# A change to a kernel

A Trainium2 kernel in raw Bass. Each change is traced through the code before it is run; then its result is given, and at the end why.

## The inputs

From the reference program:

~~~python
kernel_name = 'mk_recurrent_d1_jaxref_r2_96d178'
~~~

The reference program's inputs, by name, type and shape:

~~~text
L0_attn_x: float32 [8, 1024, 512]
L0_attn_local_qkv_w: float32 [512, 384]
L0_attn_sparse_qkv_w: float32 [512, 384]
L0_attn_memory_bank: float32 [64, 128]
L0_attn_memory_proj_w: float32 [512, 128]
L0_attn_mem_out_w: float32 [256, 128]
L0_attn_mem_out_b: float32 [128]
L0_attn_pred_in_w: float32 [512, 128]
L0_attn_pred_in_b: float32 [128]
L0_attn_pred1_w: float32 [128, 256]
L0_attn_pred1_b: float32 [256]
L0_attn_pred2_w: float32 [256, 128]
L0_attn_pred2_b: float32 [128]
L0_attn_warboss_w: float32 [512, 512]
L0_attn_warboss_b: float32 [512]
L0_ffn_w1: float32 [512, 2048]
L0_ffn_b1: float32 [2048]
L0_ffn_w2: float32 [2048, 512]
L0_ffn_b2: float32 [512]
~~~

## The kernel

This version passes the check below. Parts that the changes do not touch are left out, as marked.

~~~python
from contextlib import ExitStack
from dataclasses import dataclass
import concourse.bass as bass
from concourse import mybir
F32 = mybir.dt.float32
F32R = mybir.dt.float32r
I32 = mybir.dt.int32
ALU = mybir.AluOpType
ACT = mybir.ActivationFunctionType
AX_X = mybir.AxisListType.X
P = 128
B, S, D = 8, 1024, 512
HD, MEM = 128, 64
WIDTH = 2048
KT = D // P
HALF = 512
TILES = S // P
HTILES = HALF // P
CH = WIDTH // P
TOPK = max(1, int(S * 0.1))
ROUNDS = (TOPK + 7) // 8
ROUNDS_S = (TOPK // 2 + 7) // 8
STEPS = 2 + (2 * ROUNDS - 1) + (2 * ROUNDS_S - 1) + 2
SCALE = HD ** -0.5
EPS = 1e-5
LOWEST, HIGHEST = -3.0e38, 3.0e38
RSQRT_SEED = float(0x5F3759DF)
NEWTON = 3
WARM = 60
MP, PI, QL, QS, KL, KS, VL, VS = range(8)
JOBS = ["mp", "pi", "ql", "ms", "p1a", "p1b", "qs", "kl", "wt", "ks", "p2",
        "tr0", "tr1", "tr2", "tr3", "mo", "v01", "v23"]
FIRST_JOBS = ["mp", "pi", "ql", "ms", "p1a", "p1b", "qs", "kl", "ks", "v01", "wt", "tr0", "p2", "tr1", "mo", "tr2",
              "tr3", "v23"]
BANKS = 6
HALVES = 2 * B
LAST = HALVES - 1
U_KS, U_KL, U_VL, U_VS = 0, 2, 4, 6
T_QL, T_QS, T_MEM, T_PRED = range(4)
def jobs(n):
    return FIRST_JOBS if n == 0 else JOBS
ORDER = [(n, name) for n in range(HALVES) for name in jobs(n) if n < LAST or name[:2] != "tr"]
PLACE = {job: KT + i for i, job in enumerate(ORDER)}
OF_PLACE = {p: job for job, p in PLACE.items()}
def product(nc, out, w_hi, w_lo, x_hi, x_lo, first, last):
    nc.tensor.matmul(out, w_hi, x_hi, start=first, stop=False)
    nc.tensor.matmul(out, w_hi, x_lo, start=False, stop=False)
    return nc.tensor.matmul(out, w_lo, x_hi, start=False, stop=last)
def build(nc, x, w, out):
    xnT_d = nc.dram_tensor("xnT_scratch", [2 * B, P, KT, 2, HALF], F32)
    kv_d = nc.dram_tensor("kv_scratch", [B, P, 8, 2, HALF], F32)
    tile_d = nc.dram_tensor("tile_scratch", [B * TILES, P, 2, 4, P], F32)
    ffn_d = nc.dram_tensor("ffn_scratch", [CH, P, 2, 2, D], F32)
    with ExitStack() as outer:
        def sb(name, shape, dt):
            return outer.enter_context(nc.sbuf_tensor(name, shape, dt))
        def sem(name):
            return outer.enter_context(nc.semaphore(name))
        ident = sb("ident", [P, P], F32)
        ww_hi = sb("ww_hi", [P, KT, D], F32R)
        with nc.sbuf_tensor("ww_raw", [P, KT, D], F32) as ww_raw:
# ... lines 62 to 68 left out
        with nc.sbuf_tensor("ffn", [P, 2, 2, D], F32R) as ffn:
            pass
        shared = Shared(
# ... lines 72 to 74 left out
            scores=outer.enter_context(nc.psum_tensor("scores", [P, S], F32)),
# ... lines 76 to 81 left out
        first = stage1(nc, outer, x, w, xnT_d, kv_d, tile_d, ffn_d, shared)
# ... lines 83 to 85 left out
            def _(sp):
                first.sync(sp)
                second.sync(sp)
            @block.gpsimd
            def _(pool):
                first.gpsimd(pool)
                second.gpsimd(pool)
            @block.scalar
            def _(act):
                first.scalar(act)
                second.scalar(act)
            @block.vector
            def _(dve):
                first.vector(dve)
                second.vector(dve)
            @block.tensor
            def _(pe):
                first.tensor(pe)
                second.tensor(pe)
# ... lines 105 to 112 left out
class Shared:
# ... lines 114 to 134 left out
    kv_st: object
    tiles_st: object
    ks_first: object
    kl_first: object
# ... lines 139 to 156 left out
    def sc(self):
        return self.early[:, 0, :]
    def larger(self):
        return self.early[:, 1, 0:S // 2]
    def smaller(self):
        return self.early[:, 1, S // 2:S]
    def prob(self, i):
        return self.early[:, 2 + i, :]
    def top_l(self):
        return self.ranks[:, 0:8 * ROUNDS]
    def top_s(self):
        return self.ranks[:, 104:105 + 8 * ROUNDS_S]
    def ranked(self):
        return self.ranks[:, 168:169 + 8 * ROUNDS_S]
    def scalars(self):
        kth, nms, mxl, nml = (self.ranks[:, 232:233], self.ranks[:, 234:236], self.ranks[:, 236:237],
                              self.ranks[:, 238:239])
        return kth, nms, mxl, nml, self.ranks[:, 240:242], self.ranks[:, 242:244]
HI, LOW = 0, 1
W1, W2 = 0, 1
def stage1(nc, outer, x, w, xnT_d, kv_d, tile_d, ffn_d, shared):
# ... lines 178 to 180 left out
    scores = shared.scores
    kv_st, tiles_st = shared.kv_st, shared.tiles_st
    XP, PIN, WT = range(3)
    LO = ["xp", "pin", "gelu", "wt"]
    LOW_OF = {"mp": "xp", "pi": "pin", "wt": "wt"}
    KV_SLOT = {"ks": 0, "kl": 1}
    SM_LOADS, BIAS_LOADS = 4, 5
    MIXING_AT, MIXING_BEHIND = (2, 3, 4, 5), "v23"
    FFN_AT = {True: "ks", False: "qs"}
    CONSTS = 3
    with ExitStack() as ctx:
        def sb(name, shape, dt):
            return ctx.enter_context(nc.sbuf_tensor(name, shape, dt))
        def sem(name):
            return outer.enter_context(nc.semaphore(name))
        kv_out = sb("kv_out", [P, 4, 2, HALF], F32R)
        tiles_out = sb("tiles_out", [P, HTILES, 2, 4, P], F32R)
        wp_hi = sb("wp_hi", [P, KT, 8 * P], F32R)
        wp_lo = sb("wp_lo", [P, KT, 8 * P], F32R)
# ... lines 200 to 215 left out
        we = sb("we", [P, HTILES, 2, MEM], F32)
        wp = tiles_out[:, :, :, :, :].rearrange("p t i s n -> p t (i s n)").bitcast(F32)
        ffn = shared.ffn
        small = shared.small
# ... lines 220 to 226 left out
        ps = ctx.enter_context(nc.psum_tensor("ps1", [P, BANKS, 512], F32))
        mp_in = sem("mp_in")
        w_in = [sem(f"w_in{k}") for k in range(KT)]
        ww_in = sem("ww_in")
        sm_in = sem("sm_in")
        bias_in = sem("bias_in")
        rows_in = sem("rows_in")
        ffn_in = sem("ffn_in")
        ffn_h = sem("ffn_h")
        ffn_l = sem("ffn_l")
        ffn_st = sem("ffn_st")
        kv_l = sem("kv1_l")
        tiles_l = sem("tiles_l")
        consts = sem("consts")
        w_h = sem("w_h")
        w_split = sem("w_split")
        sm_split = sem("sm_split")
        bkT_ps = sem("bkT_ps")
        bkT_out = sem("bkT_out")
        bkT_split = sem("bkT_split")
        bm_ps = sem("bm_ps")
        bm_out = sem("bm_out")
        bm_split = sem("bm_split")
        x_in = sem("x_in")
        x0_in = [sem(f"x0_in{t}") for t in range(HTILES)]
# ... lines 252 to 267 left out
        def done(n, name):
            return PLACE[n, name] + 1
        def bank(n, name):
            return PLACE[n, name] % BANKS
        def bank_free(n, name):
            p = PLACE[n, name]
            return p - BANKS + 1 if p >= BANKS else None
        def lo(n, name):
            return n * len(LO) + LO.index(name) + 1
        def first(n):
            return n == 0
        def sync(sp):
# ... lines 280 to 290 left out
            def column(name):
                return w[name].rearrange("(p a) -> p a", a=1)
# ... lines 293 to 305 left out
            sp.dma_start(half_bias[:, :], w["warboss_b"].partition_broadcast(P)).then_inc(rows_in, 16)
            sp.dma_start(shared.ww_raw[:, :, :], w["warboss_w"].rearrange("(k p) n -> p k n", p=P)).then_inc(ww_in, 16)
            def load_ffn(chunk):
                raw = ffn[:, :, LOW, :].bitcast(F32)
                sp.dma_start(raw[:, W1, :].rearrange("p (k n) -> p k n", n=P),
                             w["w1"].rearrange("(k p) n -> p k n", p=P)[:, :, bass.ds(chunk * P, P)])\
                    .then_inc(ffn_in, 16)
                sp.dma_start(raw[:, W2, :], w["w2"].rearrange("(c p) n -> p c n", p=P)
                             [:, bass.ds(chunk, 1), :].rearrange("p c n -> p (c n)")).then_inc(ffn_in, 16)
            load_ffn(0)
            def first_tile():
                sp.wait_ge(kv_st, 32 * (LAST - 2))
                sp.wait_ge(tiles_st, 16 * (LAST - 2))
                sp.dma_start(shared.tl0[:, :, :, :].bitcast(F32).rearrange("p i s n -> p (i s n)"),
                             tile_d[0, :, :, :, :].rearrange("p i s n -> p (i s n)")).then_inc(shared.tl0_first, 16)
                sp.dma_start(shared.ks[:, :, :, :].bitcast(F32).rearrange("p u s n -> p (u s n)"),
                             kv_d[0, :, U_KS:U_KS + 2, :, :].rearrange("p u s n -> p (u s n)"))\
                    .then_inc(shared.ks_first, 16)
            def first_local():
                sp.dma_start(shared.kl[:, :, :, :].bitcast(F32).rearrange("p u s n -> p (u s n)"),
                             kv_d[0, :, U_KL:U_KL + 2, :, :].rearrange("p u s n -> p (u s n)"))\
                    .then_inc(shared.kl_first, 16)
            def first_slot():
                sp.wait_ge(job_done, done(LAST - 1, "v23"))
                sp.wait_ge(xnT_st, 16 * LAST)
                sp.dma_start(xnT[:, 0, :, :, :].bitcast(F32).rearrange("p k s n -> p (k s n)"),
                             xnT_d[0, :, :, :, :].rearrange("p k s n -> p (k s n)")).then_inc(shared.xnT_first, 16)
                sp.dma_start(shared.tl1[:, :, :, :].bitcast(F32).rearrange("p i s n -> p (i s n)"),
                             tile_d[1, :, :, :, :].rearrange("p i s n -> p (i s n)")).then_inc(shared.tl1_first, 16)
                sp.dma_start(shared.w10[:, :, :].bitcast(F32).rearrange("p s n -> p (s n)"),
                             ffn_d[0, :, W1, :, :].rearrange("p s n -> p (s n)")).then_inc(shared.w10_first, 16)
                sp.dma_start(shared.w12[:, :, :].bitcast(F32).rearrange("p s n -> p (s n)"),
                             ffn_d[2, :, W1, :, :].rearrange("p s n -> p (s n)")).then_inc(shared.w12_first, 16)
            def first_ffn():
                for to, of, ready in ((shared.w11[:, :, :], ffn_d[1, :, W1, :, :], shared.w11_first),
                                      (shared.w20[:, :, :], ffn_d[0, :, W2, :, :], shared.w20_first)):
                    sp.dma_start(to.bitcast(F32).rearrange("p s n -> p (s n)"),
                                 of.rearrange("p s n -> p (s n)")).then_inc(ready, 16)
            def steps(b):
                for hh in range(2):
                    n = 2 * b + hh
                    def load_half():
                        sp.wait_ge(xn_ready, n + 2)
                        sp.dma_start(xin[:, :, :],
                                     x[bass.ds(b + 1, 1), hh * HALF:(hh + 1) * HALF, :]
                                     .rearrange("a (t p) d -> p (a t) d", p=P)).then_inc(x_in, 16)
                    if n < LAST - 1:
                        load_half()
                    if n == LAST:
                        first_slot()
                    sp.wait_ge(xlo_ready, KT * (n + 1))
                    sp.dma_start(xnT_d[bass.ds(n, 1), :, :, :, :].rearrange("a p k s n -> p (a k s) n"),
                                 xnT[:, hh, :, :, :].bitcast(F32).rearrange("p k s n -> p (k s) n")).then_inc(xnT_st, 16)
                    def store_kv(first_slot):
                        own = slice(first_slot, first_slot + 2)
                        sp.dma_start(kv_d[bass.ds(b, 1), :, :, :, :]
                                     .rearrange("a p (u h) s n -> p (a u) h (s n)", h=2)[:, own, hh, :],
                                     kv_out[:, own, :, :].bitcast(F32).rearrange("p u s n -> p u (s n)")).then_inc(kv_st, 16)
                    if n == LAST - 2:
                        first_tile()
                    if n == LAST - 1:
                        first_local()
                    def store_ffn():
                        sp.wait_ge(ffn_l, n + 1)
                        sp.dma_start(ffn_d[bass.ds(n, 1), :, :, :, :].rearrange("a p i s n -> p (a i s n)"),
                                     ffn[:, :, :, :].bitcast(F32).rearrange("p i s n -> p (i s n)")).then_inc(ffn_st, 16)
                    if not first(n):
                        store_ffn()
                    sp.wait_ge(kv_l, 4 * n + 2)
                    store_kv(0)
                    def store_tiles():
                        sp.wait_ge(tiles_l, 4 * n + 4)
                        sp.dma_start(tile_d[bass.ds(n * HTILES, HTILES), :, :, :, :]
                                     .rearrange("t p i s n -> p t (i s n)"),
                                     tiles_out[:, :, :, :, :].bitcast(F32).rearrange("p t i s n -> p t (i s n)"))\
                            .then_inc(tiles_st, 16)
                    if first(n):
                        store_ffn()
                        store_tiles()
                    sp.wait_ge(ffn_st, 16 * n + 16)
                    if n < LAST:
                        load_ffn(n + 1)
                    else:
                        first_ffn()
                    if not first(n):
                        store_tiles()
                    sp.wait_ge(kv_l, 4 * n + 4)
                    store_kv(2)
            for b in range(B):
                steps(b)
            sp.wait_ge(xnT_st, 16 * 2 * B)
        def gpsimd(pool):
            pool.memset(sm[MEM:P, 6, :], 0.0).then_inc(consts, 1)
            pool.wait_ge(consts, 1)
            pool.memset(ident[:, :], 0.0).then_inc(consts, 1)
            pool.wait_ge(consts, 2)
            pool.affine_select(out=ident[:, :], in_=ident[:, :], compare_op=ALU.not_equal, fill=1.0,
                               base=0, pattern=[[-1, P]], channel_multiplier=1).then_inc(consts, 1)
            def left(value, hi, ready):
                pool.tensor_tensor(value, value.bitcast(F32), hi.bitcast(F32), ALU.subtract).then_inc(ready, 1)
            def steps(b):
                for hh in range(2):
                    n = 2 * b + hh
                    slots = {"ql": T_QL, "qs": T_QS, "kl": "kl", "ks": "ks", "p2": T_PRED, "mo": T_MEM,
                             "v01": 0, "v23": 1}
                    for name in (name for name in jobs(n) if name in slots):
                        slot = slots[name]
                        pool.wait_ge(bank_read, done(n, name))
                        if name in ("kl", "ks"):
                            left(kv_out[:, KV_SLOT[name], LOW, :], kv_out[:, KV_SLOT[name], HI, :], kv_l)
                        elif name in ("v01", "v23"):
                            c = slice(2 * P * slot, 2 * P * (slot + 1))
                            left(kv_out[:, 2:4, LOW, c], kv_out[:, 2:4, HI, c], kv_l)
                        else:
                            left(tiles_out[:, :, LOW, slot, :], tiles_out[:, :, HI, slot, :], tiles_l)
                        if name == FFN_AT[first(n)]:
                            pool.wait_ge(ffn_h, n + 1)
                            left(ffn[:, :, LOW, :], ffn[:, :, HI, :], ffn_l)
            for b in range(B):
                steps(b)
        def scalar(act):
            def weights(k):
                act.wait_ge(w_in[k], 32)
                nc.scalar.activation(wp_hi[:, k, 2 * P:8 * P], wp[:, k, 2 * P:8 * P], ACT.Copy).then_inc(w_h, 1)
            def tokens(k):
                act.wait_ge(job_done, k + 1)
                nc.scalar.activation(xnT[:, 0, k, HI, :], ps[:, k, :], ACT.Copy).then_inc(bank_read, 1)
            for t in (1, 3):
                act.dma_start(xin[:, t, :], x[0, t * P:(t + 1) * P, :]).then_inc(x0_in[t], 16)
# ... lines 435 to 443 left out
            def steps(b):
                for hh in range(2):
                    n = 2 * b + hh
                    for name in jobs(n):
# ... lines 448 to 459 left out
                            for t in range(HTILES):
                                last = nc.scalar.activation(we[:, t, 0, :], mscore[:, t, :], ACT.Exp,
                                                            bias=nmx[:, t:t + 1], accum_out=esum[:, t:t + 1])
                        elif name in ("p1a", "p1b"):
                            c = int(name == "p1b")
                            last = nc.scalar.activation(gelu[:, c, :], src, ACT.Gelu, bias=b_p1[:, c:c + 1])
                        elif name in ("ql", "qs", "p2", "mo"):
                            if name == "ql":
                                if first(n):
                                    act.wait_ge(w_first, 1)
                                    act.wait_ge(w_split, 5)
                                else:
                                    act.wait_ge(tiles_st, 16 * n)
                            slot = {"ql": T_QL, "qs": T_QS, "p2": T_PRED, "mo": T_MEM}[name]
                            value = tiles_out[:, :, LOW, slot, :].bitcast(F32)
                            high = tiles_out[:, :, HI, slot, :]
                            src = src.rearrange("p (t n) -> p t n", n=P)
                            if name in ("p2", "mo"):
                                bias = b_p2 if name == "p2" else b_mo
                                nc.scalar.activation(value, src, ACT.Identity, bias=bias[:, :])
                                last = nc.scalar.activation(high, src, ACT.Identity, bias=bias[:, :])
                            else:
                                nc.scalar.activation(value, src, ACT.Copy)
                                last = nc.scalar.activation(high, src, ACT.Copy)
                        elif name in ("kl", "ks"):
                            if name == "kl":
                                if not first(n):
                                    act.wait_ge(kv_st, 32 * n)
                            nc.scalar.activation(kv_out[:, KV_SLOT[name], LOW, :].bitcast(F32), src, ACT.Copy)
                            last = nc.scalar.activation(kv_out[:, KV_SLOT[name], HI, :], src, ACT.Copy)
                        elif name in ("v01", "v23"):
                            c = slice(2 * P * int(name == "v23"), 2 * P * int(name == "v23") + 2 * P)
                            src = src.rearrange("p (t h n) -> p t h n", t=2, h=2)
                            nc.scalar.activation(kv_out[:, 2:4, LOW, c].bitcast(F32)
                                                 .rearrange("p h (t n) -> p t h n", n=P), src, ACT.Copy)
                            last = nc.scalar.activation(kv_out[:, 2:4, HI, c]
                                                        .rearrange("p h (t n) -> p t h n", n=P), src, ACT.Copy)
                        else:
                            k = int(name[2])
                            if k == 0:
                                act.wait_ge(xlo_ready, KT * (n + 1))
                                if not first(n):
                                    act.wait_ge(xnT_st, 16 * n)
                            last = nc.scalar.activation(xnT[:, 1 - hh, k, HI, :], src, ACT.Copy)
                        last.then_inc(bank_read, 1)
                        if (n, name) == (0, "mp"):
# ... lines 506 to 514 left out
                        if name == MIXING_BEHIND and n in MIXING_AT:
                            k = MIXING_AT.index(n)
                            act.wait_ge(ww_in, 16)
                            nc.scalar.activation(ww_hi[:, k, :], shared.ww_raw[:, k, :], ACT.Copy).then_inc(ww_h, 1)
                        if (n, name) == (LAST - 1, "qs"):
                            act.wait_ge(shared.ss_done, 1)
                            nc.scalar.activation(shared.sc(), scores[:, :], ACT.Copy, scale=SCALE)\
                                .then_inc(shared.sc_ready, 1)
                        if (n, name) == (LAST, "pi"):
                            act.wait_ge(shared.nml_ready, 1)
                            nc.scalar.activation(shared.prob(0), scores[:, :], ACT.Exp, bias=nml[:, :], scale=SCALE,
                                                 accum_out=sums[:, 0:1]).then_inc(shared.el_ready, 1)
                            act.wait_ge(shared.nms_ready, 1)
                            nc.scalar.activation(shared.prob(1), shared.sc(), ACT.Exp, bias=nms[:, 0:1])\
                                .then_inc(shared.es_ready, 1)
                        if (n, name) == (LAST, "mo"):
                            act.wait_ge(shared.invl_ready, 1)
                            nc.scalar.activation(shared.prob(0), shared.prob(0), ACT.Copy, scale=inv[:, 0:1])\
                                .then_inc(shared.pl_ready, 1)
                        if name == FFN_AT[first(n)]:
                            act.wait_ge(ffn_in, 32 * n + 32)
                            nc.scalar.activation(ffn[:, :, HI, :], ffn[:, :, LOW, :].bitcast(F32), ACT.Copy)\
                                .then_inc(ffn_h, 1)
            for b in range(B):
                steps(b)
        def vector(dve):
            def subtract(out, value, hi):
                return nc.vector.tensor_tensor(out, value, hi.bitcast(F32), ALU.subtract)
            def layer_norm_parts(n):
                if not first(n):
                    nc.vector.sem_clear(ln_step)
                if not first(n):
                    dve.wait_ge(x_in, 16 * n)
                step = [0]
                def link(ins):
                    ins.then_inc(ln_step, 1)
                    step[0] = step[0] + 1
                    dve.wait_ge(ln_step, step[0])
# ... lines 553 to 577 left out
            def layer_norm(n):
                for _ in layer_norm_parts(n):
                    pass
# ... lines 581 to 586 left out
            for k in range(KT):
                dve.wait_ge(bank_read, k + 1)
                subtract(xnT[:, 0, k, LOW, :], ps[:, k, :], xnT[:, 0, k, HI, :])\
                    .then_inc(xlo_ready, 1)
            def low_weights(m, size):
                c = slice(m * P, (m + size) * P)
                subtract(wp_lo[:, :, c], wp[:, :, c], wp_hi[:, :, c]).then_inc(w_split, 1)
            dve.wait_ge(w_h, 1 + KT)
            low_weights(QL, 1)
            low_weights(QS, 1)
            def small_weights():
                dve.wait_ge(sm_in, 16 * SM_LOADS)
                dve.wait_ge(consts, CONSTS)
                nc.vector.tensor_copy(sm_hi[:, :, :], sm[:, 0:6, :]).then_inc(sm_split, 1)
                dve.wait_ge(sm_split, 1)
                subtract(sm_lo[:, :, :], sm[:, 0:6, :], sm_hi[:, :, :]).then_inc(sm_split, 1)
            top_l, top_s, ranked = shared.top_l(), shared.top_s(), shared.ranked()
            larger, smaller, step = shared.larger(), shared.smaller(), shared.step
            def first_search():
                done = [1]
                def count(ins):
                    ins.then_inc(step, 1)
                    done[0] += 1
                    return done[0]
# ... lines 611 to 616 left out
                for r in range(ROUNDS):
                    own = slice(8 * r, 8 * r + 8)
                    dve.wait_ge(step, l_step)
                    l_step = count(nc.vector.max(top_l[:, own], larger[:, :]))
                    if r < ROUNDS_S:
                        own_s = slice(1 + 8 * r, 9 + 8 * r)
                        dve.wait_ge(step, s_step)
                        s_step = count(nc.vector.max(top_s[:, own_s], smaller[:, :]))
                    if r < ROUNDS - 1:
                        dve.wait_ge(step, l_step)
                        l_step = count(nc.vector.match_replace(larger[:, :], top_l[:, own], larger[:, :], LOWEST))
                    if r < ROUNDS_S - 1:
                        dve.wait_ge(step, s_step)
# ... lines 630 to 643 left out
            def steps(b):
                for hh in range(2):
# ... lines 646 to 660 left out
                    if n in parts:
                        next(parts[n])
                    if n == LAST:
                        dve.wait_ge(shared.sl_done, 1)
                        nc.vector.tensor_reduce(mxl[:, :], scores[:, :], AX_X, ALU.max).then_inc(shared.nml_step, 1)
# ... lines 666 to 669 left out
                    part = ps[:, bank(n, "ms"), :].rearrange("p (t i m) -> p t i m", i=2, m=MEM)
                    nc.vector.tensor_copy(mscore[:, :, :], part[:, :, 1, :]).then_inc(ms_step, 1)
                    dve.wait_ge(ms_step, 2 * n + 1)
                    nc.vector.tensor_tensor(mscore[:, :, :], mscore[:, :, :], part[:, :, 0, :], ALU.add)\
# ... lines 674 to 712 left out
                    for k in range(KT):
                        dve.wait_ge(bank_read, done(n, f"tr{k}"))
                        subtract(xnT[:, 1 - hh, k, LOW, :], ps[:, bank(n, f"tr{k}"), :],
                                 xnT[:, 1 - hh, k, HI, :]).then_inc(xlo_ready, 1)
                    if first(n):
                        dve.wait_ge(rows_in, 16 * 2)
# ... lines 719 to 730 left out
        def tensor(pe):
            def transposes(k, bk):
                for t in range(HTILES):
                    last = nc.tensor.transpose(ps[:, bk, t * P:(t + 1) * P], xn[:, t, k * P:(k + 1) * P],
                                               ident[:, :])
                return last
# ... lines 737 to 739 left out
            def first_transposes(t, k):
                return nc.tensor.transpose(ps[:, k, t * P:(t + 1) * P], xn[:, t, k * P:(k + 1) * P], ident[:, :])
# ... lines 742 to 769 left out
            def bank_projection():
                pe.wait_ge(bkT_split, 1)
                pe.wait_ge(sm_split, 2)
                product(nc, scores[:, 0:P], bkT_s[:, 0, :, :], bkT_s[:, 1, :, :], sm_hi[:, 1, :],
                        sm_lo[:, 1, :], True, True).then_inc(bm_ps, 1)
            def first_scores(slot, keys, ready):
                tl0 = shared.tl0
                for j in range(2):
                    last = product(nc, scores[:, j * 512:(j + 1) * 512], tl0[:, HI, slot, :], tl0[:, LOW, slot, :],
                                   keys[:, j, HI, :], keys[:, j, LOW, :], True, True)
                last.then_inc(ready, 1)
# ... lines 781 to 871 left out
def stage2(nc, outer, x, xnT_d, kv_d, tile_d, ffn_d, shared, out):
# ... lines 873 to 875 left out
    HC = CH // HTILES
    BC = 2 * CH
    W1_RING, W2_RING, TL_RING = 2, 4, 4
    kv_st, tiles_st = shared.kv_st, shared.tiles_st
    SLOTS = B * TILES
    CHUNKS = HALVES * CH
    with ExitStack() as ctx:
        def sb(name, shape, dt):
            return ctx.enter_context(nc.sbuf_tensor(name, shape, dt))
        def sem(name):
            return outer.enter_context(nc.semaphore(name))
# ... lines 887 to 908 left out
        hid = ctx.enter_context(nc.psum_tensor("hid", [P, HALF], F32))
        o = ctx.enter_context(nc.psum_tensor("o", [P, D], F32))
        acc = ctx.enter_context(nc.psum_tensor("acc", [P, HTILES, D], F32))
# ... lines 912 to 942 left out
        R_SUMS, R_GATE = 1, 4
        R_MAX, R_INVERSE = (5, 2, 5, 3), (6, 3, 6, 4)
        R_MIX_EVEN, R_MIX_ODD = 1, (None, 5, None, 7)
        def known_first(v, least):
            return v < least
        def mixed_of(m):
            return pT[:, 0, :] if m == SLOTS - 1 else mixed[:, m % 3, :]
        def h_of(C, c):
            if C >= CHUNKS - 2:
                return xnT[:, 0, c % 2, HI, :], xnT[:, 0, c % 2, LOW, :]
            return h_hi[:, c % 2, :], h_lo[:, c % 2, :]
        def head_raw():
            return pT[:, 0, :]
        def last_tanh(t):
            return sc[t // 2][:, (t % 2) * D:(t % 2 + 1) * D]
        def residual_of(m):
            return {SLOTS - 2: larger, SLOTS - 1: smaller}[m] if m >= SLOTS - 2 else xin[:, m % 2, :]
        def sync(sp):
            def load_w1(C, c):
                if C >= CHUNKS:
                    return
                sp.wait_ge(f1_done, C - W1_RING + 1)
                sp.dma_start(w1[c % W1_RING].bitcast(F32).rearrange("p s n -> p (s n)"),
                             ffn_d[c % CH, :, W1, :, :].rearrange("p s n -> p (s n)"))\
                    .then_inc(w1_in[c % W1_RING], 16)
            def load_w2(C, c):
                if C >= CHUNKS:
                    return
                if not known_first(C, W2_RING):
                    sp.wait_ge(f2_done, C - W2_RING + 1)
                sp.dma_start(w2[c % W2_RING].bitcast(F32).rearrange("p s n -> p (s n)"),
                             ffn_d[c % CH, :, W2, :, :].rearrange("p s n -> p (s n)"))\
                    .then_inc(w2_in[c % W2_RING], 16)
            def load_kv(unit, src):
                sp.dma_start(units[unit][:, :, :, :].bitcast(F32).rearrange("p u s n -> p (u s n)"),
                             kv_d[bass.ds(src, 1), :, unit:unit + 2, :, :]
                             .rearrange("a p u s n -> p (a u s n)")).then_inc(kv_in[unit], 16)
            def load_xn(h, parity, src):
                if not known_first(h, 2):
                    sp.wait_ge(f1_done, CH * (h - 1))
                for k in range(KT):
                    sp.dma_start(xnT[:, parity, k, :, :].bitcast(F32).rearrange("p s n -> p (s n)"),
                                 xnT_d[bass.ds(src, 1), :, k, :, :].rearrange("a p s n -> p (a s n)"))\
                        .then_inc(xnT_in[parity][k], 16)
            def load_tl(m, T, src):
                if not known_first(m, TL_RING):
                    sp.wait_ge(mix_done, m - TL_RING + 1)
                sp.dma_start(tl[T % TL_RING][:, :, :, :].bitcast(F32).rearrange("p i s n -> p (i s n)"),
                             tile_d[bass.ds(src, 1), :, :, :, :].rearrange("a p i s n -> p (a i s n)"))\
                    .then_inc(tl_in[T % TL_RING], 16)
            def load_x(m):
                b, T = m // TILES, m % TILES
                if m >= SLOTS - 2:
                    sp.wait_ge(masked, SLOTS)
                elif not known_first(m, 2):
                    sp.wait_ge(fin_ready, m - 1)
                ready = xr_last[T % 2] if m >= SLOTS - 2 else xr_in[T % 2]
                sp.dma_start(residual_of(m), x[b, T * P:(T + 1) * P, :]).then_inc(ready, 16)
            def store(m):
                b, T = m // TILES, m % TILES
                if m < SLOTS - HTILES:
                    sp.wait_ge(fin_ready, m + 1)
                else:
                    sp.wait_ge(fin_last, m + 1 + HTILES - SLOTS)
                sp.dma_start(out[b, T * P:(T + 1) * P, :], gate[:, T % HTILES, :]).then_inc(out_st[T % HTILES], 16)
            def slot(m):
                b, T, F = m // TILES, m % TILES, m - 1
                C = c = HC * F
                nb = b + 1
                def finished():
                    if not known_first(m, 5):
                        store(m - 5)
                    if not known_first(m, 3):
                        load_x(m - 3)
                    if m + 2 < SLOTS:
                        load_tl(m + 2, T + 2, m + 2)
# ... lines 1019 to 1021 left out
                if T == 0 and b < B:
                    sp.wait_ge(pv_done, m - 1)
                    load_kv(U_VL, b)
                if m > 1:
                    load_w1(C + 2, c + 2)
                    load_w2(C + 3, c + 3)
                if F % TILES == 1:
                    load_xn(2 * (F // TILES) + 1, 1, 2 * (F // TILES) + 1)
                if F % TILES == HTILES + 1 and F // TILES < B - 1:
                    load_xn(2 * (F // TILES) + 2, 0, 2 * (F // TILES) + 2)
                load_w1(C + 3, c + 3)
                if m == 1:
                    sp.wait_ge(tiles_st, 16 * HALVES)
                    load_w2(1, 1)
                    sp.wait_ge(kv_st, 32 * HALVES)
                    load_kv(U_VL, 0)
                    load_tl(2, 2, 2)
                    load_w2(2, 2)
                    load_w2(3, 3)
                if T == TILES - 1 and nb < B:
                    sp.wait_ge(sl_done, m + 1)
                    load_kv(U_KL, nb)
                load_w2(C + 4, c + 4)
                if T % 2 == 1:
                    finished()
# ... lines 1047 to 1057 left out
            for m in range(1, SLOTS + 1):
                slot(m)
            for m in (SLOTS - 2, SLOTS - 1):
                load_x(m)
# ... lines 1062 to 1065 left out
        def scalar(act):
            def sparse_scores(m, parity):
                act.wait_ge(ss_done, m + 1)
                if not known_first(m, 2):
                    act.wait_ge(masked, m - 1)
                nc.scalar.activation(sc[parity], scores[:, :], ACT.Copy, scale=SCALE).then_inc(sc_ready, 1)
            def chunk(C, c):
                act.wait_ge(f1_done, C + 1)
                if not known_first(C, 2):
                    act.wait_ge(h_l, C - 1)
                    if C < CHUNKS - 2:
                        act.wait_ge(f2_done, C - 1)
                bias = b1[:, c % CH:c % CH + 1]
                src = o if C == 1 else hid
                nc.scalar.activation(h32[:, c % 2, :], src[:, :], ACT.Relu, bias=bias)
                nc.scalar.activation(h_of(C, c)[0], src[:, :], ACT.Relu, bias=bias).then_inc(h_h, 1)
            def transposed(g, t):
# ... lines 1083 to 1086 left out
                for j in range(2):
                    if not known_first(i, 1):
                        act.wait_ge(pT_l, 2 * i - 1 + j)
                    c = slice(j * 512, (j + 1) * 512)
                    nc.scalar.activation(pT[:, j, :], scores[:, c], ACT.Copy)
                    nc.scalar.activation(pT_s[:, j * HTILES:(j + 1) * HTILES, HI, t, :],
                                         scores[:, c].rearrange("p (t n) -> p t n", n=P), ACT.Copy)\
                        .then_inc(pT_h, 1)
            def head_out(g, head):
                act.wait_ge(pv_done, g + 1)
                act.wait_ge(pT_l, 4 * g + 4)
                nc.scalar.activation(head_raw(), o[:, :], ACT.Copy).then_inc(at_h, 1)
            def gates(m, t):
                act.wait_ge(sum_ready, m + 1)
                if not known_first(m, 1):
                    act.wait_ge(gate_ready, m)
                nc.scalar.activation(th[:, :], gate[:, t, :], ACT.Tanh,
                                     scale=0.5).then_inc(tanh_ready, 1)
            def sparse_probabilities(m, own):
                act.wait_ge(invs_ready, m + 1)
                nc.scalar.activation(prob[own], prob[own], ACT.Copy, scale=inv[:, 1:2]).then_inc(ps_ready, 1)
            def sparse_exponents(m, T):
                act.wait_ge(nms_ready, m + 1)
                nc.scalar.activation(prob[1 + T % 2], sc[T % 2], ACT.Exp,
                                     bias=nms[:, T % 2:T % 2 + 1]).then_inc(es_ready, 1)
            def local_exponents(m):
                act.wait_ge(nml_ready, m + 1)
                nc.scalar.activation(prob[0], scores[:, :], ACT.Exp, bias=nml[:, :], scale=SCALE,
                                     accum_out=sums[:, 0:1]).then_inc(el_ready, 1)
            def local_probabilities(m):
                act.wait_ge(invl_ready, m + 1)
                nc.scalar.activation(prob[0], prob[0], ACT.Copy, scale=inv[:, 0:1])\
                    .then_inc(pl_ready, 1)
            def slot(m):
                T, F = m % TILES, m - 1
                C = c = HC * F
# ... lines 1123 to 1150 left out
            for m in range(1, SLOTS):
                slot(m)
            last = SLOTS - 1
            C = c = HC * last
# ... lines 1155 to 1168 left out
        def gpsimd(pool):
            def lo(out_, value, hi_, ready):
                return nc.gpsimd.tensor_tensor(out_, value, hi_.bitcast(F32), ALU.subtract).then_inc(ready, 1)
            def chunk(C, c):
                pool.wait_ge(h_h, C + 1)
                high, low = h_of(C, c)
                lo(low, h32[:, c % 2, :], high, h_l)
            def transposed(g, t):
                i = 2 * g + t
                for j in range(2):
                    pool.wait_ge(pT_h, 2 * i + j + 1)
                    half = slice(j * HTILES, (j + 1) * HTILES)
                    lo(pT_s[:, half, LOW, t, :], pT[:, j, :].rearrange("p (t n) -> p t n", n=P),
                       pT_s[:, half, HI, t, :], pT_l)
            def head_out(g, head):
                pool.wait_ge(at_h, g + 1)
                at, second = head_raw()[:, 0:2 * P], head_raw()[:, 2 * P:4 * P]
                nc.gpsimd.tensor_tensor(at, at, second, ALU.add).then_inc(at_step, 1)
                pool.wait_ge(at_step, 2 * g + 1)
                nc.gpsimd.tensor_copy(at_hi[:, head, :], at).then_inc(at_step, 1)
                pool.wait_ge(at_step, 2 * g + 2)
                lo(at_lo[:, head, :], at, at_hi[:, head, :], at_l)
            def residual(m):
                t = m % HTILES
                pool.wait_ge(gate_ready, m + 1)
                pool.wait_ge(mix_ready, m + 1)
                nc.gpsimd.tensor_tensor(gate[:, t, :], gate[:, t, :], mixed_of(m), ALU.mult)\
                    .then_inc(prod_ready, 1)
                pool.wait_ge(prod_ready, m + 1)
                pool.wait_ge(xr_in[m % 2], 8 * (m - m % 2) + 16)
                nc.gpsimd.tensor_tensor(gate[:, t, :], gate[:, t, :], residual_of(m), ALU.add)\
                    .then_inc(fin_ready, 1)
            def slot(m):
                C = c = HC * (m - 1)
# ... lines 1203 to 1221 left out
        def vector(dve):
            def apply_threshold(m, T):
                dve.wait_ge(step, 1 + STEPS * (T + 1))
                dve.wait_ge(es_ready, m + 1)
                nc.vector.scalar_tensor_tensor(out=prob[1 + T % 2], in0=sc[T % 2], scalar=kth[:, :],
                                               in1=prob[1 + T % 2], op0=ALU.is_ge, op1=ALU.mult,
                                               accum_out=sums[:, 1:2]).then_inc(masked, 1)
                dve.wait_ge(masked, m + 1)
                nc.vector.reciprocal(inv[:, 1:2], sums[:, 1:2]).then_inc(invs_ready, 1)
            def sums_of_half(h, tiles=range(HTILES)):
                for t in tiles:
                    if t < HTILES - 1:
                        dve.wait_ge(ffn_done, (HTILES - 1) * h + t + 1)
                    else:
                        dve.wait_ge(f2_done, CH * (h + 1))
                    if not known_first(h, 1):
                        dve.wait_ge(out_st[t], 16 * h)
                    nc.vector.tensor_tensor(gate[:, t, :], acc[:, t, :], b2[:, :], ALU.add).then_inc(sum_ready, 1)
            def gates(m, t):
                dve.wait_ge(tanh_ready, m + 1)
                nc.vector.scalar_tensor_tensor(out=gate[:, t, :], in0=th[:, :], scalar=1.0, in1=gate[:, t, :],
                                               op0=ALU.add, op1=ALU.mult).then_inc(gate_ready, 1)
            def mix(m):
                dve.wait_ge(mix_done, m + 1)
                if not known_first(m, 3) and m < SLOTS - 1:
                    dve.wait_ge(prod_ready, m - 2)
                nc.vector.scalar_tensor_tensor(out=mixed_of(m), in0=o[:, :], scalar=0.5, in1=half_bias[:, :],
                                               op0=ALU.mult, op1=ALU.add).then_inc(mix_ready, 1)
            def full_max(m):
                dve.wait_ge(sl_done, m + 1)
                nc.vector.tensor_reduce(mxl[:, :], scores[:, :], AX_X, ALU.max).then_inc(nml_step, 1)
                dve.wait_ge(nml_step, m + 1)
                nc.vector.tensor_scalar(nml[:, :], mxl[:, :], -SCALE, None, ALU.mult).then_inc(nml_ready, 1)
            def full_inverse(m):
                dve.wait_ge(el_ready, m + 1)
                nc.vector.reciprocal(inv[:, 0:1], sums[:, 0:1]).then_inc(invl_ready, 1)
# ... lines 1258 to 1260 left out
                def count(ins):
                    ins.then_inc(step, 1)
                    done[0] += 1
                    return done[0]
# ... lines 1265 to 1306 left out
            def slot(m):
                T = m % TILES
                apply_threshold(m - 1, (T - 1) % TILES)
                if T == 0:
                    nc.vector.sem_clear(step)
                    nc.vector.memset(top_s[:, 0:1], HIGHEST).then_inc(step, 1)
                    dve.wait_ge(step, 1)
                search(m, T)
# ... lines 1315 to 1339 left out
        def tensor(pe):
            def f1(C, c, h):
                r, parity = c % W1_RING, (c // CH) % 2
                if C == 0:
                    pe.wait_ge(shared.bank_read, PLACE[LAST, "wt"] + 1)
                    pe.wait_ge(shared.w10_first, 16)
                    pe.wait_ge(shared.xnT_first, 16)
                elif C == 1:
                    pe.wait_ge(shared.bank_read, PLACE[LAST, "ks"] + 1)
                    pe.wait_ge(shared.w11_first, 16)
                elif C == 2:
# ... lines 1351 to 1364 left out
            def f2(C, c, h, tiles=range(HTILES)):
# ... lines 1366 to 1372 left out
                for t in tiles:
# ... lines 1374 to 1380 left out
                    elif c % CH == CH - 1:
                        last.then_inc(ffn_done, 1)
            def head_scores(r, slot, unit, done):
                for j in range(2):
                    last = product(nc, scores[:, j * 512:(j + 1) * 512], tl[r][:, HI, slot, :],
                                   tl[r][:, LOW, slot, :], units[unit][:, j, HI, :], units[unit][:, j, LOW, :],
                                   True, True)
                last.then_inc(done, 1)
            def transposes(own):
                for j in range(TILES):
                    last = nc.tensor.transpose(scores[:, j * P:(j + 1) * P], prob[own][:, j * P:(j + 1) * P],
                                               ident[:, :])
                last.then_inc(tr_done, 1)
# ... lines 1394 to 1407 left out
            def mix(m, r):
                n = slice((r % 2) * P, (r % 2 + 1) * P)
                for j in range(2):
                    product(nc, o[:, :], at_hi[:, j, n], at_lo[:, j, n], ww_hi[:, j, :], ww_lo[:, j, :],
                            j == 0, False)
                for j in (T_MEM, T_PRED):
                    last = product(nc, o[:, :], tl[r][:, HI, j, :], tl[r][:, LOW, j, :], ww_hi[:, j, :],
                                   ww_lo[:, j, :], False, j == T_PRED)
                last.then_inc(mix_done, 1)
            def sparse_scores(m, T, b):
                r = T % TL_RING
                if m == 1:
                    pe.wait_ge(shared.tl1_first, 16)
                else:
                    pe.wait_ge(tl_in[r], 16 * (m // TL_RING) + (16 if r > 1 else 0))
                if T == 0:
                    pe.wait_ge(kv_in[U_KS], 16 * b)
                head_scores(r, T_QS, U_KS, ss_done)
            def slot(m):
                b, T, F = m // TILES, m % TILES, m - 1
                C, c = HC * F, HC * (F % TILES)
# ... lines 1429 to 1514 left out
def program(nc, ins, out):
    names = {n.removeprefix("L0_attn_").removeprefix("L0_ffn_"): a for n, a in ins.items()}
    build(nc, names["x"], names, out)
_OUT = ((B, S, D), "float32")
_ORDER = ["L0_attn_x", "L0_attn_local_qkv_w", "L0_attn_sparse_qkv_w", "L0_attn_memory_bank",
# ... lines 1520 to 1522 left out
def kernel(**inputs):
# ... lines 1524 to 1529 left out
    for name in _ORDER:
        a = _np.ascontiguousarray(inputs[name])
        arrays[f"in_{name}"] = a
        args[name] = nc.dram_tensor(f"in_{name}", a.shape, _mybir.dt.from_np(a.dtype), kind="ExternalInput").ap()
    shape, dtype = _OUT
    out = nc.dram_tensor("out_0", shape, _mybir.dt.from_np(_np.dtype(dtype)), kind="ExternalOutput").ap()
# ... lines 1536 to 1539 left out
~~~

## The check

Each version is built for the chip and then run in the instruction-level simulator with its race detector on. The run must end, and the outputs must be finite and agree with the reference within bounds. A version can fail by a data race, a semaphore race, a deadlock, NaN or inf, wrong values, a read of memory that it has not written, or a refusal by the build. The simulator fills memory that was never written with NaN and refuses most reads of bytes that still belong to an earlier tile.

## Change 1, to the kernel above

~~~diff
--- before.py
+++ after.py
@@ -236,6 +236,7 @@
         ffn_l = sem("ffn_l")
         ffn_st = sem("ffn_st")
         kv_l = sem("kv1_l")
+        queries_st = sem("queries_st")
         tiles_l = sem("tiles_l")
         consts = sem("consts")
         w_h = sem("w_h")
@@ -315,7 +316,8 @@
             load_ffn(0)
             def first_tile():
                 sp.wait_ge(kv_st, 32 * (LAST - 2))
-                sp.wait_ge(tiles_st, 16 * (LAST - 2))
+                sp.wait_ge(queries_st, 32)
+                sp.wait_ge(tiles_st, 16 * (LAST - 2) + 16)
                 sp.dma_start(shared.tl0[:, :, :, :].bitcast(F32).rearrange("p i s n -> p (i s n)"),
                              tile_d[0, :, :, :, :].rearrange("p i s n -> p (i s n)")).then_inc(shared.tl0_first, 16)
                 sp.dma_start(shared.ks[:, :, :, :].bitcast(F32).rearrange("p u s n -> p (u s n)"),
@@ -369,26 +371,35 @@
                         sp.wait_ge(ffn_l, n + 1)
                         sp.dma_start(ffn_d[bass.ds(n, 1), :, :, :, :].rearrange("a p i s n -> p (a i s n)"),
                                      ffn[:, :, :, :].bitcast(F32).rearrange("p i s n -> p (i s n)")).then_inc(ffn_st, 16)
-                    if not first(n):
+                    def store_first_tiles(slot):
+                        own = slice(slot, slot + 2)
+                        for part in (HI, LOW):
+                            sp.dma_start(tile_d[bass.ds(n * HTILES, HTILES), :, part, own, :]
+                                         .rearrange("t p i n -> p t (i n)"),
+                                         tiles_out[:, :, part, own, :].bitcast(F32).rearrange("p t i n -> p t (i n)"))\
+                                .then_inc(queries_st if slot == 0 else tiles_st, 16)
+                    if first(n):
+                        sp.wait_ge(tiles_l, 2)
+                        store_first_tiles(0)
+                    else:
                         store_ffn()
                     sp.wait_ge(kv_l, 4 * n + 2)
                     store_kv(0)
-                    def store_tiles():
-                        sp.wait_ge(tiles_l, 4 * n + 4)
-                        sp.dma_start(tile_d[bass.ds(n * HTILES, HTILES), :, :, :, :]
-                                     .rearrange("t p i s n -> p t (i s n)"),
-                                     tiles_out[:, :, :, :, :].bitcast(F32).rearrange("p t i s n -> p t (i s n)"))\
-                            .then_inc(tiles_st, 16)
                     if first(n):
                         store_ffn()
-                        store_tiles()
+                        sp.wait_ge(tiles_l, 4)
+                        store_first_tiles(2)
                     sp.wait_ge(ffn_st, 16 * n + 16)
                     if n < LAST:
                         load_ffn(n + 1)
                     else:
                         first_ffn()
                     if not first(n):
-                        store_tiles()
+                        sp.wait_ge(tiles_l, 4 * n + 4)
+                        sp.dma_start(tile_d[bass.ds(n * HTILES, HTILES), :, :, :, :]
+                                     .rearrange("t p i s n -> p t (i s n)"),
+                                     tiles_out[:, :, :, :, :].bitcast(F32).rearrange("p t i s n -> p t (i s n)"))\
+                            .then_inc(tiles_st, 16)
                     sp.wait_ge(kv_l, 4 * n + 4)
                     store_kv(2)
             for b in range(B):
@@ -418,7 +429,7 @@
                             left(kv_out[:, 2:4, LOW, c], kv_out[:, 2:4, HI, c], kv_l)
                         else:
                             left(tiles_out[:, :, LOW, slot, :], tiles_out[:, :, HI, slot, :], tiles_l)
-                        if name == FFN_AT[first(n)]:
+                        if name == FFN_AT[n < 2]:
                             pool.wait_ge(ffn_h, n + 1)
                             left(ffn[:, :, LOW, :], ffn[:, :, HI, :], ffn_l)
             for b in range(B):
@@ -469,8 +480,12 @@
                                     act.wait_ge(w_first, 1)
                                     act.wait_ge(w_split, 5)
                                 else:
-                                    act.wait_ge(tiles_st, 16 * n)
+                                    act.wait_ge(queries_st, 32)
+                                    if n > 1:
+                                        act.wait_ge(tiles_st, 16 * n + 16)
                             slot = {"ql": T_QL, "qs": T_QS, "p2": T_PRED, "mo": T_MEM}[name]
+                            if (n, name) == (1, "p2"):
+                                act.wait_ge(tiles_st, 32)
                             value = tiles_out[:, :, LOW, slot, :].bitcast(F32)
                             high = tiles_out[:, :, HI, slot, :]
                             src = src.rearrange("p (t n) -> p t n", n=P)
@@ -531,7 +546,7 @@
                             act.wait_ge(shared.invl_ready, 1)
                             nc.scalar.activation(shared.prob(0), shared.prob(0), ACT.Copy, scale=inv[:, 0:1])\
                                 .then_inc(shared.pl_ready, 1)
-                        if name == FFN_AT[first(n)]:
+                        if name == FFN_AT[n < 2]:
                             act.wait_ge(ffn_in, 32 * n + 32)
                             nc.scalar.activation(ffn[:, :, HI, :], ffn[:, :, LOW, :].bitcast(F32), ACT.Copy)\
                                 .then_inc(ffn_h, 1)
@@ -1031,7 +1046,7 @@
                     load_xn(2 * (F // TILES) + 2, 0, 2 * (F // TILES) + 2)
                 load_w1(C + 3, c + 3)
                 if m == 1:
-                    sp.wait_ge(tiles_st, 16 * HALVES)
+                    sp.wait_ge(tiles_st, 16 * HALVES + 16)
                     load_w2(1, 1)
                     sp.wait_ge(kv_st, 32 * HALVES)
                     load_kv(U_VL, 0)
~~~

### Trace

1. The diff hunk by hunk.
 - Stage 1 gains the semaphore `queries_st`.
 - `first_tile` waits `queries_st >= 32` and `tiles_st >= 16 * (LAST - 2) + 16`.
 - SP `steps`: half 0 stores `tiles_out` in four DMAs (slots 0-1 HI and LOW on `queries_st`, slots 2-3 HI and LOW on `tiles_st`). Later halves keep the single store, now inline.
 - Pool: the ffn low part follows `FFN_AT[n < 2]`, so half 1 moves from "qs" to "ks".
 - Act: "ql" waits `queries_st >= 32` and, for n > 1, `tiles_st >= 16n + 16`. (1, "p2") waits `tiles_st >= 32`.
 - Act: the ffn high part follows `FFN_AT[n < 2]`.
 - Stage 2, m == 1: `tiles_st >= 16 * HALVES + 16`.

2. Operands of the new DMAs. `tile_d` is [64, 128, 2, 4, 128]. `tile_d[ds(0, 4), :, part, own, :]` has dims t, p, i, n = 4, 128, 2, 128. `"t p i n -> p t (i n)"` merges i (step 128) with n (step 1), which is contiguous, giving 128 x 4 x 256. The SBUF side `tiles_out[:, :, part, own, :]` is [128, 4, 2, 128] and merges to 128 x 4 x 256. Partitions come from dim 0, as the Trainium skill's SBUF page requires. F32R is bitcast to F32 against an F32 DRAM tensor, so there is no cast on the SP queue. Both shapes are legal.

3. Does half 0 still write every byte of its tiles? Parts HI and LOW times slots {0,1} and {2,3} cover the 2 x 4 blocks exactly once, for tiles 0 to 3. No destination overlaps between the four DMAs.

4. Is the data for the first pair ready at `tiles_l >= 2`? Pool in half 0 walks ql, qs, kl, ks, v01, p2, mo, v23. The tiles_l increments come from ql (1), qs (2), p2 (3), mo (4). T_QL and T_QS are slots 0 and 1; T_MEM and T_PRED are 2 and 3. Each `left` runs after `bank_read`, which the second Act copy (HI) increments, so at 2 both parts of slots 0-1 are complete and at 4 those of slots 2-3. A Pool increment fires when all eight cores have finished that instruction. The values match.

5. `tiles_out` is also the raw weight buffer `wp`. Could the first store or write touch it early? The stores only read after Act has written, and Act still passes `w_split >= 5` at (0, "ql") before any write. That guard is unchanged. Some of the lines raising w_split are left out, but the diff does not touch them.

6. Reuse in half 1, slots 0-1. Act at (1, "ql") waits `queries_st >= 32`. Only two DMAs ever increment it, 16 each, so 32 means both have landed entirely. The Trainium skill's DMA page warns that two DMAs sharing a semaphore can fill each other's count, but waiting for the full total escapes that. "qs" follows on Act. Pool's LOW writes follow `bank_read` of half 1, so they are behind the same wait.

7. Reuse in half 1, slots 2-3. JOBS has "p2" before "mo", so the wait at (1, "p2") guards both jobs. Could the 32 be met partly by half 1's store? That store waits `tiles_l >= 8`, which needs Pool's p2 and mo of half 1, and they need Act past this very wait. So only half 0's two DMAs can supply the 32. Closed by `sp.wait_ge(tiles_l, 4 * n + 4)`.

8. Later halves. After half 0 tiles_st reaches 32, after half 1 it reaches 48, after half n it reaches 16n + 32. Act at (2, "ql") waits 48: everything through half 1. At n = 8 it waits 144, equal to 32 + 7*16. At n = 15 it waits 256, equal to 32 + 14*16. The next store cannot be in flight, since it needs tiles_l from the half that is waiting. Exact each time.

9. `first_tile` runs at n = 13 before that half's tile store. The wait is 16*13 + 16 = 224, and halves 0 to 12 give 32 + 12*16 = 224. With `queries_st >= 32` all of `tile_d[0]` has landed, all four quarters. `first_slot` reads `tile_d[1]` later on the same SP, behind those waits.

10. Stage 2 waits 272, and the total is 32 + 15*16 = 272. Too high would be a hang; it is exact. The loads of tiles 2 and up come from SP after this. The queries of half 0 were already waited for by SP in `first_tile`.

11. SP order in half 0: xnT store, `tiles_l >= 2`, first pair, `kv_l >= 2`, store_kv(0), `ffn_l >= 1`, ffn store, `tiles_l >= 4`, second pair, `ffn_st >= 16`, load_ffn(1), `kv_l >= 4`, store_kv(2). Does any new early wait need something SP issues later? Pool's ql and qs need Act's ql and qs, which need `w_first`, `w_split` and job_done, fed by loads issued before `steps`. `ffn_l` 1 comes at "ks" from load_ffn(0). `tiles_l` 4 was already awaited before load_ffn(1) in the old code's path (`store_tiles()` stood before it). No cycle shows.

12. The ffn move in half 1. Act after ks waits `ffn_in >= 64`. load_ffn(1) is issued in half 0 once `ffn_st >= 16`, so the old ffn contents have been stored before the raw reload, and Act's HI write comes after the reload. Pool then waits `ffn_h >= 2` after its own ks work, and the increment order stays 1, 2, 3. Both engines use the same key "ks", so neither runs a half without the other.

13. Could half 1 hang there? SP needs `ffn_l >= 2` before store_kv(0) of half 1. Act reaches ks through "ql" (queries_st, half 0), "kl" (`kv_st >= 32`, both half 0 stores) and "ks". None depends on SP's half 1 stores. SP's wait for `xn_ready` 3 belongs to the layer norm, whose lines are left out; the printed Act waits up to ks in half 1 do not rest on it. At (1, "p2") the 32 was issued in half 0 too. In half 2 both engines return to "qs"; load_ffn(2) is issued in half 1 after `ffn_st >= 32`, before half 1's tile store. Act (2, "ql") waits 48 first, which needs only half 1 work. No cycle.

14. kv counts: kl, ks give kv_l 4n + 2 and v01, v23 give 4n + 4 in both job orders; moving the ffn work does not alter them. `kv_out` protection by `kv_st >= 32 * n` is untouched.

15. Names and resources: `queries_st` is made in stage 1's scope and used only by its `sync` and `scalar` closures. One more semaphore is taken; the total cannot be formed because declarations are left out. No SBUF or PSUM is added. Another tiles_st wait in a left-out line cannot be checked.

16. Forecast: no fault is found. The riskiest new access is Act's overwrite of slots 2-3 in half 1 while half 0's second pair may still be reading; `act.wait_ge(tiles_st, 32)` at (1, "p2") closes it with an exact total. The version is expected to pass.

Verdict before the run: it passes the check (chance of passing: 93 in 100).

### Result

The version passed the check. It also gave the right result on a Trainium2 chip.

## Why change 1 passed

A near version failed with a semaphore race:

~~~text
SemaphoreRace: Activation (I-4014) waits for semaphore $102 tiles_st >= 32, which can be met by SP (I-85) (incremented it to 16), SP (I-86) (incremented it to 32) and also by SP (I-92) (incremented it to 48), SP (I-93) (incremented it to 64): on hardware the wait may pass after either.
~~~

From that version to this one:

~~~diff
--- before.py
+++ after.py
@@ -237,4 +237,5 @@
         ffn_st = sem("ffn_st")
         kv_l = sem("kv1_l")
+        queries_st = sem("queries_st")
         tiles_l = sem("tiles_l")
         consts = sem("consts")
@@ -316,5 +317,6 @@
             def first_tile():
                 sp.wait_ge(kv_st, 32 * (LAST - 2))
-                sp.wait_ge(tiles_st, 16 * (LAST - 2) + 48)
+                sp.wait_ge(queries_st, 32)
+                sp.wait_ge(tiles_st, 16 * (LAST - 2) + 16)
                 sp.dma_start(shared.tl0[:, :, :, :].bitcast(F32).rearrange("p i s n -> p (i s n)"),
                              tile_d[0, :, :, :, :].rearrange("p i s n -> p (i s n)")).then_inc(shared.tl0_first, 16)
@@ -376,5 +378,5 @@
                                          .rearrange("t p i n -> p t (i n)"),
                                          tiles_out[:, :, part, own, :].bitcast(F32).rearrange("p t i n -> p t (i n)"))\
-                                .then_inc(tiles_st, 16)
+                                .then_inc(queries_st if slot == 0 else tiles_st, 16)
                     if first(n):
                         sp.wait_ge(tiles_l, 2)
@@ -479,8 +481,10 @@
                                     act.wait_ge(w_split, 5)
                                 else:
-                                    act.wait_ge(tiles_st, 16 * n + (48 if n > 1 else 16))
+                                    act.wait_ge(queries_st, 32)
+                                    if n > 1:
+                                        act.wait_ge(tiles_st, 16 * n + 16)
                             slot = {"ql": T_QL, "qs": T_QS, "p2": T_PRED, "mo": T_MEM}[name]
                             if (n, name) == (1, "p2"):
-                                act.wait_ge(tiles_st, 64)
+                                act.wait_ge(tiles_st, 32)
                             value = tiles_out[:, :, LOW, slot, :].bitcast(F32)
                             high = tiles_out[:, :, HI, slot, :]
@@ -1043,5 +1047,5 @@
                 load_w1(C + 3, c + 3)
                 if m == 1:
-                    sp.wait_ge(tiles_st, 16 * HALVES + 48)
+                    sp.wait_ge(tiles_st, 16 * HALVES + 16)
                     load_w2(1, 1)
                     sp.wait_ge(kv_st, 32 * HALVES)
~~~

The easiest place to break is Act's reuse of `tiles_out` in half 1. Half 0 now stores it in four DMAs. SP issues the second pair after `sp.wait_ge(tiles_l, 4)`, without waiting for the first pair to land.

In the near version all four raised `tiles_st`. Act at (1, "ql") waited 16 * 1 + 16 = 32, likely I-4014. The message says 32 can be met by I-85 and I-86 or also by I-92 and I-93. The Trainium skill's DMA page gives the reason: DMAs in flight on one semaphore fill each other's count, so 32 did not prove that slots 0-1 had been read.

The line `.then_inc(queries_st if slot == 0 else tiles_st, 16)` separates the pairs. `queries_st` gets only 2 * 16 = 32, so `act.wait_ge(queries_st, 32)` needs both query stores. `act.wait_ge(tiles_st, 32)` at (1, "p2") needs both stores of slots 2-3. Half 1's own store cannot help meet it, because it waits `tiles_l` >= 8, which needs Act's p2 and mo of half 1.

Later waits equal the sum issued so far: 48 at n = 2, 224 in `first_tile`, 272 in stage 2. The rule comes from the message and that page; the counts come from the code. The new version passed in the simulator and was right on a chip; the near version on a chip is not run.

The trace in hindsight. Steps 6 and 7 decided it: full total on `queries_st`, and half 1's store held back until Act has passed (1, "p2"). Step 6 also named the shared-count hazard that the near version hit. Recounted: 16n + 32 after half n, so 144 at n = 8, 256 at n = 15, 224 in `first_tile` and 272 at the end, all as written. Steps 5, 13 and 15 left doubts on unprinted lines (raising of `w_split`, layer norm, semaphore total, other `tiles_st` waits); the clean result shows no failure from them.

To carry over. When one store is split into several DMAs that may be in flight together, check each wait for a part of them: the counts of later DMAs on the same semaphore must not be able to meet it, so a part waited for early needs its own semaphore or an order before the next issue.
